# Loading of the later expert weight matrices in halves, and the magnitude pass that waits on them

A Trainium2 kernel in raw Bass, reviewed for correctness before it was run.

## The reference

~~~python
import numpy as np
import jax
import jax.numpy as jnp
def _softmax(x, axis=-1):
    return jax.nn.softmax(x, axis=axis)
def _gelu(x):
    return jax.nn.gelu(x, approximate=True)
def _silu(x):
    return jax.nn.silu(x)
def _sigmoid(x):
    return jax.nn.sigmoid(x)
def _layernorm(x, axis=-1, eps=1e-05):
    m = jnp.mean(x, axis=axis, keepdims=True)
    v = jnp.var(x, axis=axis, keepdims=True)
    return (x - m) / jnp.sqrt(v + eps)
def _scatter_add(tgt, idx, src, axis=0):
    return tgt.at[idx].add(src)
def _segment_sum(src, seg, n):
    return jax.ops.segment_sum(src, seg, n)
kernel_name = 'mk_seq_preln_d1_jaxref_r4_531247'
def setup_inputs(seed: int=0):
    np.random.seed(seed)
    _w = jnp.asarray
    def _L0_attn_setup():
        import jax, jax.numpy as jnp
        import numpy as np
        D_MODEL = 256
        NHEAD = 16
        HEAD_DIM = D_MODEL // NHEAD
        key = jax.random.key(seed)
        ks = jax.random.split(key, 5)
        s = 1.0 / np.sqrt(D_MODEL)
        x = jax.random.normal(ks[0], (4, 512, D_MODEL), dtype=jnp.float32)
        W_qkv = jax.random.uniform(ks[1], (D_MODEL, 3 * D_MODEL), jnp.float32, -s, s)
        b_qkv = jax.random.uniform(ks[2], (3 * D_MODEL,), jnp.float32, -s, s)
        W_out = jax.random.uniform(ks[3], (D_MODEL, D_MODEL), jnp.float32, -s, s)
        b_out = jax.random.uniform(ks[4], (D_MODEL,), jnp.float32, -s, s)
        return {'x': x, 'W_qkv': W_qkv, 'b_qkv': b_qkv, 'W_out': W_out, 'b_out': b_out}
    _L0_attn_in = _L0_attn_setup()
    def _L0_ffn_setup():
        import jax, jax.numpy as jnp
        import numpy as np
        B, L, D, H, E, TOP_K = (4, 512, 256, 1024, 8, 2)
        LN_EPS = 1e-05
        key = jax.random.key(seed)
        ks = jax.random.split(key, 8)
        x = jax.random.normal(ks[0], (B, L, D), dtype=jnp.float32)
        gate_w = jax.random.normal(ks[1], (D, E), dtype=jnp.float32) / np.sqrt(D)
        w1 = jax.random.normal(ks[2], (E, D, H), dtype=jnp.float32) / np.sqrt(D)
        b1 = jnp.zeros((E, H), dtype=jnp.float32)
        w2 = jax.random.normal(ks[3], (E, H, D), dtype=jnp.float32) / np.sqrt(H)
        b2 = jnp.zeros((E, D), dtype=jnp.float32)
        gamma = jnp.ones((D,), dtype=jnp.float32)
        beta = jnp.zeros((D,), dtype=jnp.float32)
        return {'x': x, 'gate_w': gate_w, 'w1': w1, 'b1': b1, 'w2': w2, 'b2': b2, 'gamma': gamma, 'beta': beta}
    _L0_ffn_in = _L0_ffn_setup()
    _d = {'L0_attn_x': _L0_attn_in['x'], 'L0_attn_W_qkv': _L0_attn_in['W_qkv'], 'L0_attn_b_qkv': _L0_attn_in['b_qkv'], 'L0_attn_W_out': _L0_attn_in['W_out'], 'L0_attn_b_out': _L0_attn_in['b_out'], 'L0_ffn_gate_w': _L0_ffn_in['gate_w'], 'L0_ffn_w1': _L0_ffn_in['w1'], 'L0_ffn_b1': _L0_ffn_in['b1'], 'L0_ffn_w2': _L0_ffn_in['w2'], 'L0_ffn_b2': _L0_ffn_in['b2'], 'L0_ffn_gamma': _L0_ffn_in['gamma'], 'L0_ffn_beta': _L0_ffn_in['beta']}
    _x0 = _d['L0_attn_x']
    _d['L0_attn_x'] = jax.random.normal(jax.random.fold_in(jax.random.key(seed), 1), (8, 512, 256), dtype=_x0.dtype)
    del _x0
    return _d
def reference(L0_attn_x, L0_attn_W_qkv, L0_attn_b_qkv, L0_attn_W_out, L0_attn_b_out, L0_ffn_gate_w, L0_ffn_w1, L0_ffn_b1, L0_ffn_w2, L0_ffn_b2, L0_ffn_gamma, L0_ffn_beta):
    def _L0_attn_ref(x, W_qkv, b_qkv, W_out, b_out):
        import jax, jax.numpy as jnp
        import numpy as np
        D_MODEL = 256
        NHEAD = 16
        HEAD_DIM = D_MODEL // NHEAD
        B, S, _ = x.shape
        scale = HEAD_DIM ** (-0.5)
        qkv = x @ W_qkv + b_qkv
        qkv = qkv.reshape(B, S, 3, NHEAD, HEAD_DIM)
        q = qkv[:, :, 0].transpose(0, 2, 1, 3)
        k = qkv[:, :, 1].transpose(0, 2, 1, 3)
        v = qkv[:, :, 2].transpose(0, 2, 1, 3)
        scores = jnp.einsum('bhqd,bhkd->bhqk', q, k) * scale
        causal = jnp.triu(jnp.ones((S, S), dtype=bool), k=1)
        scores = jnp.where(causal[None, None], -jnp.inf, scores)
        attn = jax.nn.softmax(scores, axis=-1)
        out = jnp.einsum('bhqk,bhkd->bhqd', attn, v)
        out = out.transpose(0, 2, 1, 3).reshape(B, S, D_MODEL)
        return out @ W_out + b_out
    def _L0_ffn_ref(x, gate_w, w1, b1, w2, b2, gamma, beta):
        import jax, jax.numpy as jnp
        import numpy as np
        B, L, D, H, E, TOP_K = (4, 512, 256, 1024, 8, 2)
        LN_EPS = 1e-05
        residual = x
        mu = jnp.mean(x, axis=-1, keepdims=True)
        var = jnp.mean(jnp.square(x - mu), axis=-1, keepdims=True)
        xn = (x - mu) * jax.lax.rsqrt(var + LN_EPS) * gamma + beta
        probs = jax.nn.softmax(jnp.einsum('bld,de->ble', xn, gate_w), axis=-1)
        w, idx = jax.lax.top_k(probs, TOP_K)
        w = w / jnp.sum(w, axis=-1, keepdims=True)
        cw = jnp.sum(w[..., None] * jax.nn.one_hot(idx, E, dtype=x.dtype), axis=2)
        h = jax.nn.gelu(jnp.einsum('bld,edh->eblh', xn, w1) + b1[:, None, None, :], approximate=False)
        out_e = jnp.einsum('eblh,ehd->ebld', h, w2) + b2[:, None, None, :]
        output = jnp.einsum('ble,ebld->bld', cw, out_e)
        return output + residual
    x = L0_attn_x
    x = x + _L0_attn_ref(_layernorm(x, axis=-1), L0_attn_W_qkv, L0_attn_b_qkv, L0_attn_W_out, L0_attn_b_out)
    x = x + _L0_ffn_ref(_layernorm(x, axis=-1), L0_ffn_gate_w, L0_ffn_w1, L0_ffn_b1, L0_ffn_w2, L0_ffn_b2, L0_ffn_gamma, L0_ffn_beta)
    return x
_drawn_inputs = setup_inputs
def setup_inputs(seed=0):
    import zlib
    import numpy as np
    out = dict(_drawn_inputs(seed))
    spreads = {'L0_ffn_b1': (0.0, 0.314),
     'L0_ffn_b2': (0.0, 0.1),
     'L0_ffn_gamma': (1.0, 0.2),
     'L0_ffn_beta': (0.0, 0.1)}
    factors = {}
    for name, (base, spread) in spreads.items():
        noise = np.random.default_rng([zlib.crc32(name.encode()), seed]).standard_normal(out[name].shape)
        drawn = base * np.exp(spread * noise) if base else spread * noise
        out[name] = jnp.asarray(drawn.astype(out[name].dtype))
    for name, factor in factors.items():
        out[name] = (out[name] * factor).astype(out[name].dtype)
    return out
~~~

## The kernel before

This version passed the check below.

Parts that the change does not touch are left out, as marked.

~~~python
import math
from contextlib import ExitStack
import concourse.bass as bass
import concourse.mybir as mybir
ALU = mybir.AluOpType
ACT = mybir.ActivationFunctionType
AX = mybir.AxisListType
F32 = mybir.dt.float32
F16 = mybir.dt.float16
BF16 = mybir.dt.bfloat16
I32 = mybir.dt.int32
P = 128
NEG = -1.0e30
EPS = 1e-5
class Area:
    def __init__(self, base, start, end):
        self.base, self.at, self.end = base, start, end
    def take(self, words, dt=F32, **dims):
        a, self.at = self.at, self.at + words
        assert self.at <= self.end, (self.at, self.end)
        v = self.base[:, a:a + words]
        if dt != F32:
# ... lines 23 to 41 left out
def build(nc, t):
    B, T, D = t["L0_attn_x"].shape
    E, _, F = t["L0_ffn_w1"].shape
    HD = 16
    H = D // HD
    SCALE = HD ** -0.5
    KC = D // P
    FC = F // P
    TT = T // P
    NT = B * TT
    N = B * T
    HG = 4
    NG = H // HG
    UNITS = B * NG
    TOPK = 2
    TILE = 256
    TC = TILE // P
    LOCAL = N // P
    assert N <= 4096
    ROW = D + E
    PAIR, HALF_ROWS = 2, P // 2
    HQ = HG // PAIR
    STACK, TOPS = 3 * HD, 2
    TOPS_AT = HALF_ROWS - TOPS
    BITS, SHIFT = 11, 13
    EW = 2 * KC * F
    HALF = EW // 4
    LATE = 2
    MIDDLE = range(2, E - LATE)
    EARLY, ROWS_UP = B, 2.0 ** 4
    PARTS = []
# ... lines 73 to 76 left out
    FULL = full
    REST = (N * TOPK - FULL * TILE + E * (P - 1)) // P
    SINGLES = E - 1
    PAIRS = -((SINGLES - REST) // TC)
    PARTS += [(B, PAIRS, FULL, TC), (B, SINGLES, FULL + PAIRS, 1)]
    TILES = FULL + PAIRS + SINGLES
    PART_OF = [i for i, (_, n, _, _) in enumerate(PARTS) for _ in range(n)]
    ALL = len(PARTS) - 2
    CHUNKS = [PARTS[i][3] for i in PART_OF]
    CHUNKS_TO = [sum(CHUNKS[0:j]) for j in range(TILES + 1)]
    WIDTH = [P * c for c in CHUNKS]
    ctx = ExitStack()
    with ctx:
        sems = {}
        def sem(name):
            if name not in sems:
                sems[name] = ctx.enter_context(nc.semaphore(name))
            return sems[name]
        def dram(name, shape, dt):
            return nc.dram_tensor(name, shape, dt).ap()
# ... lines 97 to 105 left out
        weights = ctx.enter_context(nc.sbuf_tensor("weights", [P, E * EW], F32))
        WORDS = 20440
        arena = ctx.enter_context(nc.sbuf_tensor("arena", [P, WORDS], F32))
        banks = ctx.enter_context(nc.psum_tensor("banks", [P, 8, 512], F32))
# ... lines 110 to 125 left out
        running = keep.take(E)
        b1_sb = keep.take(E * FC, e=E, c=FC)
        stat = keep.take(32)
        tops = keep.take(2 * 2 * E, m=2, h=2, e=E)
# ... lines 130 to 135 left out
        column_of = keep.take(TILES, I32)
        b1_now = [keep.take(FC) for _ in range(2)]
        share = keep.take(TC * E, c=TC, e=E)
        weight = [keep.take(TC) for _ in range(2)]
        weight_u = [keep.take(TC) for _ in range(2)]
        HEAD = keep.at
        S_TOP, S_SCALE, S_TMP, S_UNDO = stat[:, 0:8], stat[:, 8:12], stat[:, 16:24], stat[:, 24:28]
        UNDO_1, UNDO_2 = stat[:, 28:29], stat[:, 29:30]
        SCALE_W = [S_SCALE[:, 0:1], S_SCALE[:, 1:2]]
        SCALE_X, SCALE_H = S_SCALE[:, 2:3], S_SCALE[:, 3:4]
        Q_OWN, Q_ALL, Q_TMP, Q_SCALE, Q_UNDO, IN_SCALE = (
            qk_stat[:, a:a + n] for a, n in ((0, 5), (5, 5), (10, 6), (16, 3), (19, 3), (22, 3)))
        EXP_SCALE = qk_stat[:, 25:26]
        a2 = Area(arena, HEAD, WORDS)
        lent = Area(weights, (E - LATE) * EW, E * EW)
        stacks = [[a2.take(HQ * T // 2, F16, h=HQ, t=T) for _ in range(2)] for _ in range(4)]
        q_st, k_st = [pair[0] for pair in stacks], [pair[1] for pair in stacks]
        STACKS_END = a2.at
        PT_AT, PT_LEN = (0, 640, 1024, 512), TT * (TT + 1) // 2 * P
        p_T = [area.take(HG * PT_LEN, h=HG, c=PT_LEN) for area in (lent, a2)]
        V_WIDE, V_LEN = 2 * HG * HD, TT * 2 * HG * HD
        v_one = [area.take(V_LEN) for area in (lent, a2)]
        v_blocks = [x[:, 0:TT * V_WIDE].rearrange("p (t d) -> p t d", t=TT) for x in v_one]
        LENT = -(-(HG * PT_LEN + V_LEN) // HALF)
        assert LENT == late_dram.shape[0] and LENT * HALF == 3 * EW // 2
        o_raw = a2.take(T)
        o_dense = [a2.take(T) for _ in range(KC)]
# ... lines 163 to 169 left out
        W_AT = a2.at
        w_parts = a2.take(EW // 4, F16, s=2, w=F)
        w_high, w_low = w_parts[:, 0, :], w_parts[:, 1, :]
        w_raw = [a2.take(HALF), w_parts.rearrange("p s w -> p (s w)").bitcast(F32)]
        W_END = a2.at
# ... lines 175 to 195 left out
        shares = a2.take(TT * E, t=TT, e=E)
        a1 = Area(weights, MIDDLE.start * EW, MIDDLE.stop * EW)
        x_in = [a1.take(TT * D, t=TT, d=D) for _ in range(4)]
        x_norm = [a1.take(TT * D, t=TT, d=D) for _ in range(2)]
# ... lines 200 to 223 left out
        a5 = Area(arena, STACKS_END, STACKS_END + HG * PT_LEN)
        h_high = a5.take(FC * TILE // 2, F16, c=FC, s=TILE)
        h_low = a5.take(FC * TILE // 2, F16, c=FC, s=TILE)
        b2_all = a5.take(E * D)
        weighed_b2 = [a5.take(TC * D, c=TC, d=D) for _ in range(2)]
# ... lines 229 to 231 left out
        IN_AT = PT_LEN
        W_V_AT = IN_AT + KC * 3 * D
        assert IN_AT >= 3 * D + 3 * D // 2 and W_V_AT + KC * D + P <= HG * PT_LEN
        in_home = p_T[1].rearrange("p h c -> p (h c)")
        w_in = in_home[:, IN_AT:IN_AT + KC * 3 * D].bitcast(F16).rearrange("p (s k n) -> p s k n", s=2, k=KC)
        b1_rows = in_home[0:E * FC, W_V_AT + KC * D:W_V_AT + KC * D + P]
        w_v = in_home[:, W_V_AT:W_V_AT + KC * D].rearrange("p (k n) -> p k n", k=KC)
        x_parts = [x.rearrange("p k t -> p (k t)").bitcast(F16).rearrange("p (s k t) -> p s k t", s=2, k=KC) for x in x_T]
        w_sb = weights[:, :].rearrange("p (e w) -> p e w", e=E)
        w_16 = weights[:, :].bitcast(F16).rearrange("p (e m k s w) -> p e m k s w", e=E, m=2, k=2, s=2)
        matrices = [(e_, m_) for e_ in [*range(E - LATE, E), *range(E - LATE)] for m_ in range(2)]
        pieces = [(e_, m_, k_) for e_ in range(E) for m_ in range(2) for k_ in range(2)]
        late_pieces = pieces[4 * (E - LATE):4 * (E - LATE) + LENT]
        splits = late_pieces + [piece for piece in pieces if piece not in late_pieces]
        W_SPLITS = len(splits)
# ... lines 247 to 253 left out
        def parts_of(i):
            e_, m_, k_ = splits[i]
            return (w_high, w_low) if i < LENT else (w_16[:, e_, m_, k_, 0, :], w_16[:, e_, m_, k_, 1, :])
        UNIT = 48
        M_SLOTS = 5
        COMBOS = 5
        E_USES = [(j, ((h, 0, 0),)) if part == 0 else (j, ((h, 3, 0), (h, 1, P)))
                  for h in range(HQ) for part in range(2) for j in range(PAIR)]
        E_USES += [(j, ((0, 2, 0), (1, 2, 2 * P))) for j in range(PAIR)]
        W_ORDER = (0, 3, 1, 2)
        AHEAD = 2 * M_SLOTS + 1
        TOPS_BY_SCALAR = 3 * NG
        table_of = {}
        def at(tick, stage, n):
            table_of.setdefault(tick, []).append((stage, n))
        for u in range(UNITS):
            base = u * UNIT
            for i in range(COMBOS):
                at(base + (2, 11, 20, 30, 39)[i], "combo", (u, i))
            at(base + 18, "mask", (u, 0))
            at(base + 36, "mask", (u, 1))
            at(base + 45, "mask", (u, 2))
            if u + 1 < UNITS:
                at(base - 9, "top_split", u + 1)
                at(base + 6, "top_turn", u + 1)
                at(base + 10, "top_copy", u + 1)
                at(base + 16, "top_in", u + 1)
            if u + 3 < UNITS:
                at(base - 4, "load_unit", u + 3)
            if u + 1 < UNITS:
                at(base + 54, "load_v", u + 1)
            after = base + UNIT
            for i, kt in enumerate(W_ORDER):
                at(after + (6, 16, 24, 34)[i], "weigh", (u, kt))
            at(after + 41, "copy_o", u)
            late = u >= UNITS - 2
            at(after + 51, "keep_o", u)
            returns = (84, 130, 136, 176, 216) if late else (70, 102, 112, 136 if u % NG else 158, 156)
            if u < 2 * NG:
                returns = (94, 126, 134, 172, 200) if u % NG < 2 else (80, 110, 116, 150, 176)
            at(after + returns[0], "move_o", u)
            at(after + returns[1], "invert", u)
            at(after + returns[2], "keep_inverse", u)
            at(after + returns[3], "move_inverse", u)
            if u % 2 == 1:
                at(after + returns[4], "divide", divmod(u // 2, KC))
        for i in range(len(matrices) - EARLY):
            at(i * 36 + 30, "load_weights", i + EARLY)
            at(i * 36 + 92, "magnitude", (i + EARLY, 0))
            at(i * 36 + 110, "magnitude", (i + EARLY, 1))
        for i in range(EARLY - 2 * LATE):
            for half in range(2):
                at((8, 17, 25, 35, 44, 54, 64, 74)[2 * i + half], "magnitude", (2 * LATE + i, half))
        at(8 * 36 + 78, "find_scales", 0)
        at(8 * 36 + 86, "keep_tops", 0)
        at(8 * 36 + 94, "spread_tops", 0)
        at(8 * 36 + 126, "find_scales_2", 0)
        split_ticks = [426 + UNIT * i for i in range(LENT)]
        split_ticks += [718 + 26 * i for i in range(W_SPLITS - LENT)]
        for i, base in enumerate(split_ticks):
            at(base - (24 if i < LENT else 35), "load_raw", i)
            at(base, "high_weights", i)
            at(base + 9, "low_weights", i)
            if i < LENT:
                at(base + 15, "store_weights", i)
        late_order = sorted(range(LENT), key=lambda i: splits[i][1])
        LATE_FIRST = [splits[i][1] for i in late_order].count(0)
        for i in late_order:
            at(UNITS * UNIT - 4, "load_late", i)
        at(UNITS * UNIT + 3, "gelu_table", 0)
        ranked_at = {}
        for b in range(B):
            base = (b + 1) * NG * UNIT
            at(base + 166, "load_again", b)
            base += 78 if b == B - 1 else 8
            for half in range(2):
                at(base + 175 + 12 * half, "out_proj", (b, half))
                at(base + 181 + 12 * half, "copy_out", (b, half))
                at(base + 193 + 12 * half, "add_out", (b, half))
            for tt in range(TT):
                at(base + 196 + 3 * tt + 9 * (tt // 2), "moments", (b, tt))
            at(base + 218, "variance", b)
            for step in range(2):
                at(base + 220 + 2 * step, "rsqrt", (b, step))
            at(base + 224, "root", b)
            for step in range(2, 5):
                at(base + 232 + 2 * step, "rsqrt", (b, step))
            at(base + 246, "shifts", b)
# ... lines 342 to 379 left out
        TILE_TICKS = 42
# ... lines 381 to 383 left out
        for j in range(-1, TILES):
            base = over + 58 + TILE_TICKS * j
            if j + 1 < TILES:
                at(base - 8, "turn", j + 1)
                at(base + 2, "bias", j + 1)
                at(base + 5, "share", j + 1)
                for c2 in range(FC // 2):
                    at(base + 21 + 5 * c2, "hidden", (j + 1, c2))
                    at(base + 26 + 5 * c2, "gelu", (j + 1, c2))
                    at(base + 29 + 5 * c2, "split_hidden", (j + 1, c2))
                at(base + 46, "weigh_b2", j + 1)
            if j >= 0:
                for p in range(FC // 2):
                    at(base + 1 + 5 * p, "expert_out", (j, p))
                at(base + 25, "make_y", j)
# ... lines 399 to 403 left out
        TURNS, O_BANK = (4, 5, 6), 7
        BANKS_A_UNIT = len(E_USES)
        TAKEN_BY = {"top_turn": "top_copy", "out_proj": "copy_out", "turn_x": "copy_x", "gate": "copy_gate",
# ... lines 407 to 417 left out
        LAST_TURN = max(i for i, use in enumerate(uses) if place_of[use[0]] < place_of[("copy_o", UNITS - 1)])
        SIDE_BANKS = (5, O_BANK)
# ... lines 420 to 473 left out
        MAGNITUDES_AT = [(2, 1), (2, 3), (4, 1), (4, 3), (6, 1), (6, 3), (7, 0), (7, 1)]
        assert len(MAGNITUDES_AT) == 2 * 2 * LATE
        OPEN = B + -AHEAD // (2 * KC)
# ... lines 477 to 479 left out
        def tensor(pe):
# ... lines 481 to 491 left out
            def project(b):
# ... lines 493 to 497 left out
                else:
                    w.wait_ge(sem("w_in_low"), 1)
                    w.wait_ge(sem("x_low"), 2 * b)
                    terms = [(k, w_in[:, wp], x_parts[b % 2][:, xp]) for k in range(KC)
                             for xp, wp in ((0, 0), (0, 1), (1, 0))]
                if b == OPEN:
# ... lines 504 to 540 left out
            def maxima_scores(u, slot, j):
                half = slice(HALF_ROWS * j, HALF_ROWS * j + TOPS_AT)
                bank = max_banks(u, slot)[:, j, :]
                blocks = (((0, 1, 0), (1, 1, 2 * P)) if slot == 4 else ((slot // 2, 3, 0),) if slot % 2 == 0 else
# ... lines 545 to 565 left out
            def scores_T(u, i, number):
                j, blocks = E_USES[i]
                half = slice(HALF_ROWS * j, HALF_ROWS * j + HALF_ROWS)
                if before_use[number] is not None:
                    w.wait_ge(*turn_free(number))
# ... lines 571 to 649 left out
            expert_of = {}
            def expert_weights(j, m_):
                return weights[:, :].bitcast(F16)[:, bass.ds(expert_of[j] * (2 * EW) + m_ * EW, EW)]
            def hidden(j, c2):
                if c2 == 0 and j not in expert_of:
# ... lines 655 to 666 left out
                if j > 0:
                    w.wait_ge(sem("gelu"), FC // 2 * (j - 1) + c2 + 1)
                else:
                    w.wait_ge(*attention_left(1 + c2))
# ... lines 671 to 679 left out
            def expert_out(j, pair):
                w2 = expert_weights(j, 1).rearrange("p (k s c n) -> p k s c n", k=2, s=2, c=FC // 2)
                if j > 0:
                    w.wait_ge(sem("y_made"), j)
# ... lines 684 to 686 left out
                w.wait_ge(sem("late_in1"), 16 * (LENT - LATE_FIRST))
                w.wait_ge(sem("h_low"), FC // 2 * j + pair + 1)
                for c in range(CHUNKS[j]):
                    for f in (2 * pair, 2 * pair + 1):
                        for i, (hp, wp) in enumerate(((h_high, 0), (h_high, 1), (h_low, 0))):
                            m = pe.matmul(bank[:, c * D:(c + 1) * D], hp[:, f, c * P:(c + 1) * P],
                                          w2[:, f // (FC // 2), wp, f % (FC // 2), :],
                                          start=(f == 0 and i == 0 and c == 0), stop=(f, i) == (FC - 1, 2),
                                          skip_group_check=True)
                if pair == FC // 2 - 1:
                    m.then_inc(sem("expert_out"), 1)
                else:
                    m.then_inc(sem("expert_parts"), 1)
            def turn_b1():
                w.wait_ge(sem("b1_in"), 16)
                pe.transpose(banks[:, 2, 0:E * FC], b1_rows, ident[0:E * FC, 0:E * FC]).then_inc(sem("b1_turned"), 1)
            def value_bias():
                w.wait_ge(sem("vectors_in"), 80)
# ... lines 705 to 707 left out
                m.then_inc(sem("value_bias"), 1)
            turn(0)
            for b in range(B):
                project(b)
                if b == 1:
                    turn_b1()
                    value_bias()
            w.wait_ge(sem("x_low"), 2 * (B - 1))
            w.wait_ge(sem("qk_low"), 2 * KC * B)
            w.wait_ge(sem("v_added"), 2 * B)
            for stage, n in timetable:
                if stage == "combo":
                    combo(*n)
                elif stage == "top_turn":
                    top_turn(n)
                elif stage == "weigh":
                    weigh(*n)
                elif stage == "out_proj":
                    out_proj(*n)
                elif stage == "turn_x":
                    turn_x(*n)
                elif stage == "gate":
                    gate(n)
                elif stage == "count":
                    count(n)
                elif stage == "hidden":
                    hidden(*n)
                elif stage == "expert_out":
                    expert_out(*n)
        def scalar(act):
            w = Once(act)
            def load_x(b):
                if b >= 4:
                    w.wait_ge(sem("normed"), b - 3)
                act.dma_start(x_in[b % 4], x_rows(b)).then_inc(sem(f"x_in{b % 4}"), 16)
            def load_weights(e_, m_):
                act.dma_start(
                    w_sb[:, e_, m_ * EW // 2:(m_ + 1) * EW // 2].rearrange("p (c n) -> p c n", c=(KC, FC)[m_]),
                    t[("L0_ffn_w1", "L0_ffn_w2")[m_]][e_].rearrange("(c p) n -> p c n", p=P)).then_inc(
                    sem(f"w_in{m_}{e_}"), 16)
            def normalise(b):
                i = group_of[b]
                col = TT * together[i].index(b)
                w.wait_ge(sem("rows_known"), i + 1)
                if b >= 2:
                    w.wait_ge(sem("x_turned"), 2 * (b - 2) + 2)
                for tt in range(TT):
                    m = act.activation(x_norm[b % 2][:, tt, :], x_in[b % 4][:, tt, :], ACT.Identity,
                                       bias=newton_1[i % 2][3][:, col + tt:col + tt + 1],
                                       scale=newton_1[i % 2][1][:, col + tt:col + tt + 1])
                m.then_inc(sem("normed"), 1)
            def turn(b):
                if b >= 2:
                    w.wait_ge(sem("qk_made"), 2 * KC * (b - 1))
                for k in range(KC):
                    w.wait_ge(sem("x_turned"), 2 * b + k + 1)
                    if b == 0:
                        act.copy(x_T[0][:, k, :], banks[:, (4, 7)[k], :]).then_inc(sem("xT"), 1)
                    else:
                        act.activation(x_parts[b % 2][:, 0, k, :], banks[:, (4, 7)[k], :], ACT.Copy,
                                       scale=ROWS_UP).then_inc(sem("xT"), 1)
            def high_inputs():
                w.wait_ge(sem("qk_scales"), 1)
                w.wait_ge(sem("w_v_turned"), KC)
                for i in range(3):
                    whole = w_v if i == 2 else w_qkv[:, :, i * D:(i + 1) * D]
                    act.activation(w_in[:, 0, :, i * D:(i + 1) * D], whole, ACT.Copy, scale=IN_SCALE[:, i:i + 1]).then_inc(
                        sem("w_in_high"), 1)
            def copy_v(b, half):
                w.wait_ge(sem("v_made"), 2 * b + half + 1)
                if b >= 2:
                    w.wait_ge(sem(f"v_store{b % 2}"), 16 * (b // 2))
                act.activation(v_out[b % 2][:, 2 * half:2 * half + 2, :],
                               banks[:, (4, 7)[half], :].rearrange("p (s n) -> p s n", s=2), ACT.Copy,
                               scale=1.0 if b == 0 else Q_UNDO[:, 2:3]).then_inc(sem("v_added"), 1)
            def store_v(b):
                w.wait_ge(sem("v_added"), 2 * b + 2)
                act.dma_start(v_dram[b].rearrange("(t p) h d -> p t (h d)", p=P),
                              v_out[b % 2]).then_inc(sem(f"v_store{b % 2}"), 16)
            def project(b):
                if b == 0:
# ... lines 789 to 894 left out
            def high_weights(i):
# ... lines 896 to 899 left out
                act.activation(parts_of(i)[0], w_raw[raw_buffer[i]], ACT.Copy, scale=SCALE_W[splits[i][1]]).then_inc(
                    sem("w_high"), 1)
            def load_late(i, e_, m_, k_):
                w.wait_ge(sem("weighed"), TT * (UNITS - 1))
                w.wait_ge(sem("w_stored"), 32 * LENT)
                act.dma_start(w_16[:, e_, m_, k_, :, :], late_dram[i]).then_inc(sem(f"late_in{m_}"), 16)
            def gelu(j, c2):
                r = FC // 2 * j + c2
                w.wait_ge(sem("staged"), j + 1)
                w.wait_ge(sem("hidden"), r + 1)
# ... lines 910 to 931 left out
            turn(0)
            load_x(4)
            for b in range(B):
                if 0 < b and b + 4 < B:
                    load_x(b + 4)
                for i in ((0, 1), (2,), (3,), (4,), (5,), (6,), (7,), ())[b]:
                    load_weights(*matrices[i])
                project(b)
            for stage, n in timetable:
                if stage == "combo":
                    exponentials(*n)
                elif stage == "top_copy":
                    top_copy(n)
                elif stage == "top_in" and n < TOPS_BY_SCALAR:
                    top_in(n)
                elif stage == "copy_o":
                    copy_o(n)
                elif stage == "copy_out":
                    copy_out(*n)
                elif stage == "copy_gate":
                    copy_gate(n)
                elif stage == "copy_count":
                    copy_count(n)
                elif stage == "copy_x":
                    copy_x(*n)
                elif stage == "scale_rows":
                    scale_rows(*n)
                elif stage == "scale_sum":
                    scale_sum(*n)
                elif stage == "gap_exp":
                    gap_exp(n)
                elif stage == "load_weights":
                    w.wait_ge(sem("qk_made"), 2 * KC * B)
                    w.wait_ge(sem("v_added"), 2 * B)
                    w.wait_ge(sem("qk_low"), 2 * KC * B)
                    for c in range(2 * KC):
                        w.wait_ge(*qk_stored(c, B - 2))
                        w.wait_ge(*qk_stored(c, B - 1))
                    for half in range(2):
                        w.wait_ge(sem(f"v_store{half}"), 16 * (B // 2))
                    load_weights(*matrices[n])
                elif stage == "high_weights":
                    high_weights(n)
                elif stage == "load_late":
                    load_late(n, *splits[n])
                elif stage == "gelu_table":
                    act.activation(Q_TMP[:, 0:1], Q_TMP[:, 0:1], ACT.Gelu)
                elif stage == "row_high":
                    split_rows(n)
                elif stage == "gelu":
                    gelu(*n)
                elif stage == "weigh_b2":
                    weigh_b2(n)
        def vector(v):
            w = Once(v)
            own = Steps(sem("vector_steps"))
            def both(out, a, b, op):
                return v.scalar_tensor_tensor(out, a, 1.0, b, ALU.mult, op)
            def numbers():
                w.wait_ge(sem("consts"), 1)
                v.tensor_copy(iota_16, scratch[:, 0:P].bitcast(I32))
                v.memset(running, 0.0)
                v.tensor_copy(prefer, scratch[:, P:P + E].bitcast(I32)).then_inc(sem("numbers"), 1)
            def rsqrt_step(step, s, y_, u_):
                if step == 0:
                    return v.tensor_scalar(y_.bitcast(I32), s.bitcast(I32), 1, None, ALU.logical_shift_right)
                if step == 1:
                    return v.tensor_scalar(y_.bitcast(I32), y_.bitcast(I32), -1.0, float(0x5F3759DF), ALU.mult, ALU.add)
                if step % 3 == 2:
                    return v.scalar_tensor_tensor(u_, y_, -0.5, y_, ALU.mult, ALU.mult)
                if step % 3 == 0:
                    return both(u_, u_, s, ALU.mult)
                return v.scalar_tensor_tensor(y_, u_, 1.5, y_, ALU.add, ALU.mult)
            def know_rows(i):
                group = together[i]
                n = TT * len(group)
                variance_, inverse, rest, minus = (x[:, 0:n] for x in newton_1[i % 2])
                if i >= 2:
                    w.wait_ge(sem("normed"), together[i - 2][-1] + 1)
                for g_, b in enumerate(group):
                    if b == 0:
# ... lines 1013 to 1071 left out
                own.mark(v.scalar_tensor_tensor(EXP_SCALE, Q_UNDO[:, 0:1], SCALE, Q_UNDO[:, 1:2], ALU.mult, ALU.mult))
                for i in range(2):
                    m = v.tensor_scalar(b_qk[:, KC * i:KC * (i + 1)], b_qk[:, KC * i:KC * (i + 1)], Q_SCALE[:, i:i + 1],
                                        None, ALU.mult)
                m.then_inc(sem("qk_scales"), 1)
            def low_inputs():
                for i in range(3):
                    w.wait_ge(sem("w_in_high"), i + 1)
                    own_w = slice(i * D, (i + 1) * D)
                    m = v.scalar_tensor_tensor(w_in[:, 1, :, own_w], w_v if i == 2 else w_qkv[:, :, own_w],
                                               IN_SCALE[:, i:i + 1], w_in[:, 0, :, own_w], ALU.mult, ALU.subtract)
                m.then_inc(sem("w_in_low"), 1)
            def low_rows(b):
                for k in range(KC):
                    w.wait_ge(sem("xT"), 2 * b + k + 1)
                    v.scalar_tensor_tensor(x_parts[b % 2][:, 1, k, :], banks[:, (4, 7)[k], :], ROWS_UP,
                                           x_parts[b % 2][:, 0, k, :], ALU.mult, ALU.subtract).then_inc(sem("x_low"), 1)
            def project(b, following):
                for c in range(2 * KC):
                    number = 2 * KC * b + c
                    low = qk_part[b % 2][c][:, 1, :]
                    if b == 0:
                        w.wait_ge(sem("qk_full"), c + 1)
                        both(low, qk_full[c % 2], qk_part[0][c][:, 0, :], ALU.subtract).then_inc(sem("qk_low"), 1)
                        if c == 0:
                            low_inputs()
                    else:
                        w.wait_ge(sem("qk_high"), number - 2 * KC + 1)
                        v.scalar_tensor_tensor(low, banks[:, 5 + c % 2, :], b_qk[:, c:c + 1], qk_part[b % 2][c][:, 0, :],
                                               ALU.add, ALU.subtract).then_inc(sem("qk_low"), 1)
                    if c == 1 and b + 1 < B:
                        low_rows(b + 1)
                    for _ in range(4):
                        next(following, None)
                    if b >= OPEN and opening[2 * KC * (b - OPEN) + c]:
                        maxima(*opening[2 * KC * (b - OPEN) + c])
                    if (b, c) in MAGNITUDES_AT:
                        magnitude(MAGNITUDES_AT.index((b, c)) // 2, (MAGNITUDES_AT.index((b, c)) % 2,))
            def magnitude(i, halves):
                e_, m_ = matrices[i]
                w.wait_ge(sem(f"w_in{m_}{e_}"), 16)
                for half in halves:
                    a = m_ * EW // 2 + half * EW // 4
                    v.tensor_reduce(tops[:, m_, half, e_:e_ + 1], w_sb[:, e_, a:a + EW // 4], AX.X, ALU.max,
                                    apply_absolute_value=True).then_inc(sem("tops"), 1)
            def find_scales():
                w.wait_ge(sem("vectors_in"), 80)
                w.wait_ge(sem("tops"), 2 * 2 * E)
                v.tensor_reduce(S_TMP[:, 0:2], tops, AX.XY, ALU.max)
                v.tensor_reduce(S_TMP[:, 2:3], gamma, AX.X, ALU.max, apply_absolute_value=True)
                v.tensor_reduce(S_TMP[:, 3:4], beta, AX.X, ALU.max, apply_absolute_value=True)
                v.tensor_reduce(S_TMP[:, 4:5], b1_sb, AX.XY, ALU.max, apply_absolute_value=True).then_inc(sem("own_tops"), 1)
            def find_scales_2():
                w.wait_ge(sem("all_tops"), 16)
                root = math.ceil(math.sqrt(D))
                m = own.mark(v.tensor_reduce(S_TOP[:, 0:5], all_rows_tops.rearrange("p (q c) -> p c q", c=5), AX.X,
                                             ALU.max))
                w.wait_ge(own.sem, m)
                m = own.mark(v.scalar_tensor_tensor(S_TOP[:, 2:3], S_TOP[:, 2:3], float(root), S_TOP[:, 3:4],
                                                    ALU.mult, ALU.add))
                w.wait_ge(own.sem, m)
                m = own.mark(v.scalar_tensor_tensor(S_TOP[:, 3:4], S_TOP[:, 2:3], float(D), S_TOP[:, 0:1],
                                                    ALU.mult, ALU.mult))
                w.wait_ge(own.sem, m)
                m = own.mark(both(S_TOP[:, 3:4], S_TOP[:, 3:4], S_TOP[:, 4:5], ALU.add))
                w.wait_ge(own.sem, m)
                m = own.mark(v.tensor_scalar(S_TMP[:, 0:4].bitcast(I32), S_TOP[:, 0:4].bitcast(I32), 23, None,
                                             ALU.logical_shift_right))
                w.wait_ge(own.sem, m)
                m = own.mark(v.tensor_scalar(S_TMP[:, 0:4].bitcast(I32), S_TMP[:, 0:4].bitcast(I32), 80.0, 200.0,
                                             ALU.max, ALU.min))
                w.wait_ge(own.sem, m)
                own.mark(v.tensor_scalar(S_TMP[:, 4:8].bitcast(I32), S_TMP[:, 0:4].bitcast(I32), -1.0,
                                         float(127 * 2 + 14), ALU.mult, ALU.add))
                m = own.mark(v.tensor_scalar(S_TMP[:, 0:4].bitcast(I32), S_TMP[:, 0:4].bitcast(I32), -14.0, None, ALU.add))
                w.wait_ge(own.sem, m)
                own.mark(v.tensor_scalar(S_SCALE.bitcast(I32), S_TMP[:, 4:8].bitcast(I32), 23, None, ALU.logical_shift_left))
                m = own.mark(v.tensor_scalar(S_UNDO.bitcast(I32), S_TMP[:, 0:4].bitcast(I32), 23, None,
                                             ALU.logical_shift_left))
                w.wait_ge(own.sem, m)
                v.tensor_scalar(gamma, gamma, SCALE_X, None, ALU.mult)
                v.tensor_scalar(beta, beta, SCALE_X, None, ALU.mult)
                v.tensor_scalar(gate_w, gate_w, S_UNDO[:, 2:3], None, ALU.mult).then_inc(sem("x_scaled"), 1)
# ... lines 1155 to 1175 left out
            def add_out(b, half):
# ... lines 1177 to 1180 left out
                else:
                    w.wait_ge(sem("v_store1"), 16 * (B // 2))
                own_x = slice(2 * half, 2 * half + 2)
                v.tensor_tensor(x2[:, own_x, :], turned[:, half, :].rearrange("p (s d) -> p s d", s=2), rows[:, own_x, :],
                                ALU.add).then_inc(sem("out_added"), 1)
# ... lines 1186 to 1394 left out
            def stage_bias(j):
                if j >= 2:
                    w.wait_ge(sem("gelu"), FC // 2 * (j - 1))
                w.wait_ge(sem("laid_out"), PART_OF[j] + 1)
                which = v.value_load(tile_of[0:1, j:j + 1], min_val=0, max_val=E - 1)
                v.tensor_copy(b1_now[j % 2], b1_sb.rearrange("p e c -> p (e c)")[:, bass.ds(which * FC, FC)]).then_inc(
                    sem("staged"), 1)
            def split_rows(b):
# ... lines 1403 to 1420 left out
            def split_hidden(j, c2):
                r = FC // 2 * j + c2
                w.wait_ge(sem("gelu"), r + 1)
                if j > 0:
                    w.wait_ge(sem("expert_out"), j)
                else:
                    w.wait_ge(sem("weighed"), TT * UNITS)
                pair, width = slice(2 * c2, 2 * c2 + 2), slice(0, WIDTH[j])
                m = own.mark(v.tensor_scalar(h_high[:, pair, width], h_32[r % 2][:, :, width], SCALE_H, None, ALU.mult))
                w.wait_ge(own.sem, m)
# ... lines 1431 to 1450 left out
            for b in range(B):
                if b == 2:
                    w.wait_ge(sem("b1_turned"), 1)
                    w.wait_ge(sem("value_bias"), 1)
                    w.wait_ge(sem("vectors_in"), 80)
                    v.tensor_copy(b1_sb.rearrange("p e c -> p (e c)"), banks[:, 2, 0:E * FC])
                    v.tensor_tensor(bias_all, banks[:, 3, 0:D], bias_all, ALU.add).then_inc(sem("bias_made"), 1)
                following = know_rows(group_of[b + 2]) if 0 < b < B - 2 else iter(())
# ... lines 1459 to 1689 left out
        def sync(sp):
# ... lines 1691 to 1762 left out
            def move_inverse(u):
# ... lines 1764 to 1768 left out
                sp.dma_start(o_inverse[k][HG * HD * half:HG * HD * (half + 1), :],
                             inverse_dram[u % 2].unsqueeze(1).broadcast_to([HG, HD, T])).then_inc(
                    sem(f"inverse_moved{u % 2}"), 16)
            def load_raw(i, e_, m_, k_):
                if raw_before[i] is not None:
                    w.wait_ge(sem("w_low"), raw_before[i] + 1)
                elif i > 0:
                    w.wait_ge(sem("w_stored"), 32 * LENT)
                n = (KC, FC)[m_]
                sp.dma_start(
                    w_raw[raw_buffer[i]].rearrange("p (c n) -> p c n", c=n // 2),
                    t[("L0_ffn_w1", "L0_ffn_w2")[m_]][e_].rearrange("(c p) n -> p c n", p=P)[
                        :, k_ * (n // 2):(k_ + 1) * (n // 2), :]).then_inc(sem(f"raw_in{raw_buffer[i]}"), 16)
            def store_weights(i):
# ... lines 1783 to 1793 left out
            def turn_tokens(j):
                w.wait_ge(*gathered_in(j))
                if j >= 2:
                    w.wait_ge(sem("hidden"), FC // 2 * (j - 1))
                else:
                    w.wait_ge(sem("scored_T"), BANKS_A_UNIT * UNITS)
# ... lines 1800 to 1883 left out
_INS = ["L0_attn_x", "L0_attn_W_qkv", "L0_attn_b_qkv", "L0_attn_W_out", "L0_attn_b_out", "L0_ffn_gate_w",
        "L0_ffn_w1", "L0_ffn_b1", "L0_ffn_w2", "L0_ffn_b2", "L0_ffn_gamma", "L0_ffn_beta"]
def kernel(**inputs):
    import numpy as np
# ... lines 1888 to 1891 left out
    for name in _INS:
        a = np.ascontiguousarray(inputs[name])
        arrays[f"in_{name}"] = a
        tensors[name] = nc.dram_tensor(f"in_{name}", a.shape, mybir.dt.from_np(a.dtype), kind="ExternalInput").ap()
    shape = inputs["L0_attn_x"].shape
    tokens, width = shape[0] * shape[1], shape[2]
    tensors["out"] = nc.dram_tensor("out", (tokens + P, width), F32, kind="ExternalOutput").ap()
# ... lines 1899 to 1902 left out
~~~

## The change

The eight expert matrices loaded during attention are now fetched as two half-size DMAs 18 ticks apart instead of one large DMA. This spreads the Activation queue's traffic more evenly among the other stages. The magnitude pass already reduces each matrix in two halves, so its first half now waits for the first DMA only and its second half for both. The eight matrices loaded early keep their single DMA and their single wait.

~~~diff
--- before.py
+++ after.py
@@ -297,9 +297,10 @@
             at(after + returns[3], "move_inverse", u)
             if u % 2 == 1:
                 at(after + returns[4], "divide", divmod(u // 2, KC))
         for i in range(len(matrices) - EARLY):
-            at(i * 36 + 30, "load_weights", i + EARLY)
+            for half in range(2):
+                at(i * 36 + 26 + 18 * half, "load_weights", (i + EARLY, half))
             at(i * 36 + 92, "magnitude", (i + EARLY, 0))
             at(i * 36 + 110, "magnitude", (i + EARLY, 1))
         for i in range(EARLY - 2 * LATE):
             for half in range(2):
@@ -744,8 +745,15 @@
                 act.dma_start(
                     w_sb[:, e_, m_ * EW // 2:(m_ + 1) * EW // 2].rearrange("p (c n) -> p c n", c=(KC, FC)[m_]),
                     t[("L0_ffn_w1", "L0_ffn_w2")[m_]][e_].rearrange("(c p) n -> p c n", p=P)).then_inc(
                     sem(f"w_in{m_}{e_}"), 16)
+            def load_half(e_, m_, half):
+                n = (KC, FC)[m_]
+                own_c = slice(half * (n // 2), (half + 1) * (n // 2))
+                act.dma_start(
+                    w_sb[:, e_, m_ * EW // 2:(m_ + 1) * EW // 2].rearrange("p (c n) -> p c n", c=n)[:, own_c, :],
+                    t[("L0_ffn_w1", "L0_ffn_w2")[m_]][e_].rearrange("(c p) n -> p c n", p=P)[:, own_c, :]).then_inc(
+                    sem(f"w_in{m_}{e_}"), 16)
             def normalise(b):
                 i = group_of[b]
                 col = TT * together[i].index(b)
                 w.wait_ge(sem("rows_known"), i + 1)
@@ -968,9 +976,9 @@
                         w.wait_ge(*qk_stored(c, B - 2))
                         w.wait_ge(*qk_stored(c, B - 1))
                     for half in range(2):
                         w.wait_ge(sem(f"v_store{half}"), 16 * (B // 2))
-                    load_weights(*matrices[n])
+                    load_half(*matrices[n[0]], n[1])
                 elif stage == "high_weights":
                     high_weights(n)
                 elif stage == "load_late":
                     load_late(n, *splits[n])
@@ -1108,10 +1116,10 @@
                     if (b, c) in MAGNITUDES_AT:
                         magnitude(MAGNITUDES_AT.index((b, c)) // 2, (MAGNITUDES_AT.index((b, c)) % 2,))
             def magnitude(i, halves):
                 e_, m_ = matrices[i]
-                w.wait_ge(sem(f"w_in{m_}{e_}"), 16)
                 for half in halves:
+                    w.wait_ge(sem(f"w_in{m_}{e_}"), 16 * (half + 1) if i >= EARLY else 16)
                     a = m_ * EW // 2 + half * EW // 4
                     v.tensor_reduce(tops[:, m_, half, e_:e_ + 1], w_sb[:, e_, a:a + EW // 4], AX.X, ALU.max,
                                     apply_absolute_value=True).then_inc(sem("tops"), 1)
             def find_scales():
~~~

## The check

The check is the build for the chip, then a run in the instruction-level simulator with its race detector on. The run must end, and the outputs must be finite and agree with the reference within bounds. The ways it can end:

A. it passes
B. a data race: two accesses to the same memory (SBUF, PSUM or DRAM) that nothing orders, a PSUM bank conflict among them
C. a semaphore race: a wait that different increments can meet, or an increment or clear that is not ordered with a wait and can change what the wait sees
D. deadlock or hang: instructions wait on each other for ever, whether the build finds the cycle, the simulator stops, or the run times out
E. NaN or inf turns up in an output or on the way
F. wrong values: finite, but they differ from the reference by more than the check allows
G. a read of memory that was never written or still holds another tile's data, or an access out of bounds
H. the build refuses the kernel: no space, an operand or instruction that the hardware rules do not allow, or a check of the builder such as low-precision accumulation
I. the chip stops the program with an error

## The review, before the run

**Semaphore `w_in{m_}{e_}` (highest risk).** For matrices 8 to 15, `load_half` runs twice, and each call ends in `.then_inc(sem(f"w_in{m_}{e_}"), 16)`. The total is 32. The vector engine waits for `16 * (half + 1)`, that is 16 before reducing half 0 and 32 before half 1.

The wait for 32 is sound, because it needs every increment of both DMAs. The wait for 16 needs closer work.

- For i = 0 the halves are issued at ticks 26 and 44, and `magnitude` of half 0 stands at tick 92. That spacing holds for every i.
- In the Activation stream the second `dma_start` follows the first with no wait for the first's completion. The waits in that branch concern `qk_made`, `v_added`, `qk_low`, `qk_stored` and `v_store`. They are the same for both halves and already met by the second.
- Nothing makes the second DMA wait until the vector engine has passed its wait for 16.

So both DMAs can be in flight on one semaphore while that wait is pending. A completion of 16 is not one event. The Trainium skill's page "DMA: Bandwidth & Descriptors" says that each participating engine posts its own +1, and that engines finish independently. It also says that a wait for an intermediate multiple of 16 can be filled by a later DMA sharing the semaphore.

Both halves have 128 partitions outermost, so each spreads over 16 engines. If 15 engines have finished half 0 and one of those has also finished half 1, the count is 16 while one engine's eight partitions of half 0 are stale. Sharing the Activation queue does not close this, since nothing orders the 16 engines against each other.

A stale read would reach `tops`, then `S_TOP`, then the scales of the fp16 split. The values might still come out right in one simulated order, but the wait can be met by different increments.

The rest of the visible code avoids this pattern. `vectors_in` is always waited at its full 80, `late_in1` at its full total and `w_stored` at `32 * LENT` in `load_raw` and `load_late`. `x_in`, `v_store` and `raw_in` have one semaphore per buffer.

**Early matrices.** `EARLY` is `B` = 8, and the opening loop loads matrices 0 to 7 whole. `16 if i < EARLY` in effect matches their single increment of 16. Safe.

**Shapes.** `EW` = 2·2·1024 = 4096, so a matrix takes 2048 words and a half 1024.
- For `m_` = 0, n = 2 and a half is one chunk of 1024 columns.
- For `m_` = 1, n = 8 and a half is four chunks of 256.
- Both match `a = m_ * EW // 2 + half * EW // 4` and the read of `EW // 4`.
- Source and destination take the same `own_c`. The two DMAs write disjoint words that cover the matrix.

**Memory reused under the loads.** Matrix 8 is expert 2, the start of `MIDDLE`, where `x_in` lived. The guards before `load_half` are unchanged and run before the first half. Starting at tick 26 instead of 30 does not weaken them.

**Later overwrite of `w_sb`.** The split weights use `SCALE_W`, which follows `find_scales` and its `w.wait_ge(sem("tops"), 2 * 2 * E)`. All 32 reductions precede it, and the second-half reductions imply all 32 increments. Safe.

**Deadlock.** The guard conditions come from the projection phase, which the tensor stream also awaits before its timetable (`qk_low`, `v_added`). Every new wait has enough increments. The last load tick is 7·36+44 = 296, before its magnitudes at 344 and 362.

**Dispatch.** `n` is now a pair, and `load_half(*matrices[n[0]], n[1])` unpacks it correctly. No visible use looks up the old key.

**Numerics and PSUM.** No arithmetic changes and no bank is touched.

The place that deserves the least trust is the wait for 16 on a semaphore fed by two DMAs that nothing orders.

Chances: A 20%, B 7%, C 67%, D 2%, E 0.5%, F 1%, G 1%, H 1%, I 0.5%.

Forecast: C

## The result

The version failed with a semaphore race.

~~~text
SemaphoreRace: DVE (I-22176) waits for semaphore $183 w_in02 >= 16, which can be met by Activation (I-19116) (incremented it to 16) and also by Activation (I-19125) (incremented it to 32): on hardware the wait may pass after either.
~~~

## The repair

A later version passed the same check. Against the failing version:

~~~diff
--- before.py
+++ after.py
@@ -293,19 +293,19 @@
                 returns = (94, 126, 134, 172, 200) if u % NG < 2 else (80, 110, 116, 150, 176)
             at(after + returns[0], "move_o", u)
             at(after + returns[1], "invert", u)
             at(after + returns[2], "keep_inverse", u)
             at(after + returns[3], "move_inverse", u)
             if u % 2 == 1:
                 at(after + returns[4], "divide", divmod(u // 2, KC))
         for i in range(len(matrices) - EARLY):
             for half in range(2):
-                at(i * 36 + 26 + 18 * half, "load_weights", (i + EARLY, half))
+                at(i * 36 + 14 + 16 * half, "load_weights", (i + EARLY, half))
             at(i * 36 + 92, "magnitude", (i + EARLY, 0))
             at(i * 36 + 110, "magnitude", (i + EARLY, 1))
         for i in range(EARLY - 2 * LATE):
             for half in range(2):
                 at((8, 17, 25, 35, 44, 54, 64, 74)[2 * i + half], "magnitude", (2 * LATE + i, half))
         at(8 * 36 + 78, "find_scales", 0)
         at(8 * 36 + 86, "keep_tops", 0)
         at(8 * 36 + 94, "spread_tops", 0)
         at(8 * 36 + 126, "find_scales_2", 0)
@@ -1111,20 +1111,20 @@
                         low_rows(b + 1)
                     for _ in range(4):
                         next(following, None)
                     if b >= OPEN and opening[2 * KC * (b - OPEN) + c]:
                         maxima(*opening[2 * KC * (b - OPEN) + c])
                     if (b, c) in MAGNITUDES_AT:
                         magnitude(MAGNITUDES_AT.index((b, c)) // 2, (MAGNITUDES_AT.index((b, c)) % 2,))
             def magnitude(i, halves):
                 e_, m_ = matrices[i]
+                w.wait_ge(sem(f"w_in{m_}{e_}"), 16 if i < EARLY else 32)
                 for half in halves:
-                    w.wait_ge(sem(f"w_in{m_}{e_}"), 16 * (half + 1) if i >= EARLY else 16)
                     a = m_ * EW // 2 + half * EW // 4
                     v.tensor_reduce(tops[:, m_, half, e_:e_ + 1], w_sb[:, e_, a:a + EW // 4], AX.X, ALU.max,
                                     apply_absolute_value=True).then_inc(sem("tops"), 1)
             def find_scales():
                 w.wait_ge(sem("vectors_in"), 80)
                 w.wait_ge(sem("tops"), 2 * 2 * E)
                 v.tensor_reduce(S_TMP[:, 0:2], tops, AX.XY, ALU.max)
                 v.tensor_reduce(S_TMP[:, 2:3], gamma, AX.X, ALU.max, apply_absolute_value=True)
                 v.tensor_reduce(S_TMP[:, 3:4], beta, AX.X, ALU.max, apply_absolute_value=True)
~~~

## Which parts matter

Each of these was run through the same check:

- only the part of the repair at lines 302 to 302 (from `at(i * 36 + 26 + 18 * half, "load_weights", (i + EARLY, half))`) of the failing version: failed with a semaphore race, as before
- only the part of the repair at lines 1120 to 1121 (from `for half in halves:`) of the failing version: passed the check

## Why

The change splits one 16-count DMA per later matrix into two, and both halves increment the same semaphore. `load_half` ends in `.then_inc(` on `sem(f"w_in{m_}{e_}"), 16)` and is scheduled twice per matrix. The count therefore runs from 0 to 32.

The new wait in `magnitude`, `16 * (half + 1) if i >= EARLY else 16`, asks for 16 before half 0 and for 32 before half 1. The 16 is the faulty one.

The tool names `w_in02`, which is m_ = 0, e_ = 2. `matrices` lists experts 6 and 7 first, then 0 to 5, so (2, 0) is entry 8. That is the first matrix loaded by the timetable, i = 0 in the loop over `len(matrices) - EARLY`. Its loads stand at ticks 26 and 44, and its half-0 reduction at tick 92.

In the Activation stream the second `dma_start` is issued with no wait on the first one's completion. Its guards (`qk_made`, `v_added`, `qk_low`, `qk_stored`, `v_store`) were already met by the first half. Nor does it wait for the vector engine to have passed its wait for 16. Both DMAs can therefore be in flight, or finished, when the vector engine tests for 16.

The two increments in the message are the first DMA taking the semaphore to 16 and the second taking it to 32. Nothing orders the second increment after the wait, so either may satisfy it. The wait therefore does not establish that half 0 in particular has landed.

The wait for 32 before half 1 is sound, because 32 is the sum of all increments. The early matrices are also sound, with one DMA each and a wait for its full 16.

The repair has two parts, and the runs of the parts decide between them.
- **The wait.** One `w.wait_ge(sem(f"w_in{m_}{e_}"), 16 if i < EARLY else 32)` now stands before the loop over halves. Applied alone it passed. It cures the fault: 32 cannot be reached until both DMAs have posted everything, so both halves are in SBUF before either reduction. The price is that the half-0 reduction can no longer begin on the first DMA alone.
- **The ticks.** Moving the loads from `i * 36 + 26 + 18 * half` to `i * 36 + 14 + 16 * half` alone failed with the same race. A schedule position orders nothing between a DMA and another engine. These ticks only issue the loads earlier, which gives the later half more time before the stricter wait. They have nothing to do with the fault.

A separate semaphore for each half, with a wait for 16 on each, would also make each wait name one DMA and keep the finer overlap. That form is not run.

The evidence does not settle whether the simulated values would have been right, since no comparison with the reference is shown for the failing version. It also does not show what the stricter wait or the moved ticks do to the run time.

## On a chip

Harm is possible on a chip: the Trainium skill's page "DMA: Bandwidth & Descriptors" says each engine posts its own +1 independently, and reports stale partitions observed on trn2 when two DMAs in flight shared a semaphore. Here a stale half would feed a maximum in `tops` and could shift the power-of-two scales, but by the code those maxima are pooled over all experts and the first read stands 48 ticks after the second load, so visible damage may be rare. No chip run is shown.

## The review in hindsight

The forecast was right, and so was the place it trusted least. The deciding step was "Nothing makes the second DMA wait until the vector engine has passed its wait for 16." It came from listing every guard in the `load_weights` branch and seeing that none concerned the first half's completion or the reduction.

The review also declined to treat the 48-tick gap or the shared Activation queue as an ordering. The run of the ticks part alone, which issues both loads earlier and so widens that gap, bore that out by failing in the same way. Its separate finding that the wait for 32 is sound matches the repair, which keeps exactly that wait.

Its count example, 15 engines done with half 0 plus one done with half 1, explains how harm could arise on hardware. The tool's message needs only the coarser fact that two increments can each meet the wait.

## What to carry to other kernels

When one DMA is split into several on the same semaphore, look at every wait below the new total. Unless the later DMA is issued only after that wait has passed, or after a wait for the earlier DMA's completion, the intermediate value can be met by either transfer. Wait for the full total, which passed here, or use one semaphore per in-flight piece, as the DMA skill page advises. Moving instructions apart in a schedule does not remove such a race.
